# A change to a kernel

A Trainium2 kernel in Tile for eight cores. Each change is traced through the code before it is run; then its result is given, and at the end why.

## The inputs

From the reference program:

~~~python
kernel_name = 'mk_adaln_d1_jaxref_r4_a59ed6'
~~~

The reference program's inputs, by name, type and shape, before any split over the cores:

~~~text
L0_attn_x: bfloat16 [1, 2048, 1024]
L0_attn_A_log: bfloat16 [1024, 16]
L0_attn_D: bfloat16 [1024]
L0_attn_x_proj_w: bfloat16 [64, 1024]
L0_attn_dt_proj_w: bfloat16 [1024, 32]
L0_attn_dt_proj_b: bfloat16 [1024]
L0_ffn_gate_w: bfloat16 [2752, 1024]
L0_ffn_up_w: bfloat16 [2752, 1024]
L0_ffn_down_w: bfloat16 [1024, 2752]
L0_ffn_gate_a: bfloat16 [16, 1024]
L0_ffn_gate_b: bfloat16 [2752, 16]
L0_ffn_up_a: bfloat16 [16, 1024]
L0_ffn_up_b: bfloat16 [2752, 16]
L0_ffn_down_a: bfloat16 [16, 2752]
L0_ffn_down_b: bfloat16 [1024, 16]
L0_c: bfloat16 [1, 1024]
L0_wmod: bfloat16 [1024, 6144]
~~~

## The kernel

This version passes the check below. Lines that stand in the diff are not repeated here, as marked.

~~~python
import concourse.bass as bass
import concourse.tile as tile
from concourse import mybir
from concourse.masks import make_identity
BF = mybir.dt.bfloat16
F32 = mybir.dt.float32
ALU = mybir.AluOpType
ACT = mybir.ActivationFunctionType
AX = mybir.AxisListType
GROUPS = [list(range(8))]
MESH = ("core_a", "core_b", "hbm")
D = 1024
NT = 2048
NS = 16
HO = 344
# ... lines 16 to 22 stand in the diff
        "L0_attn_D": (MESH,),
        "L0_attn_dt_proj_w": (MESH, None),
        "L0_attn_dt_proj_b": (MESH,),
        "L0_ffn_gate_w": (MESH, None),
        "L0_ffn_up_w": (MESH, None),
        "L0_ffn_gate_b": (MESH, None),
        "L0_ffn_up_b": (MESH, None),
        "L0_ffn_down_w": (None, MESH),
        "L0_ffn_down_a": (None, MESH),
    }
def kernel(tc, ins, outs):
    nc = tc.nc
    pid = nc.partition_id()
    x = ins["L0_attn_x"]
    wmod = ins["L0_wmod"]
    out = outs[0]
    cst = tc.tile_pool(name="cst", bufs=1)
    scn = tc.tile_pool(name="scn", bufs=2)
# ... lines 41 to 49 stand in the diff
        Aneg = cst.tile([128, NS], F32, name="Aneg")
        dtb = cst.tile([128, 1], F32, name="dtb")
# ... lines 52 to 63 stand in the diff
        nc.sync.dma_start(out=cT[:], in_=ins["L0_c"][0, :].rearrange("(p k) -> p k", p=128))
        xn = pro.tile([128, 2, D], BF, name="xn")
        for a in range(2):
            nc.sync.dma_start(out=xn[:, a, :], in_=x[0, bass.ds(pid * 256 + 128 * a, 128), :])
        wm = pro.tile([128, 8, 256], BF, name="wm")
        nc.scalar.dma_start(out=wm[:], in_=wmod[:, bass.ds(pid * 256, 256)].rearrange("(p k) c -> p k c", p=128))
        wx = pro.tile([64, D], BF, name="wx")
        nc.sync.dma_start(out=wx[:], in_=ins["L0_attn_x_proj_w"][:, :])
        wg = pro.tile([128, 4, 8, 128], BF, name="wg")
        for j in range(1):
            nc.scalar.dma_start(out=wg[:, j], in_=wmod[:, bass.ds(pid * 128 + 2048 + 1024 * j, 128)].rearrange("(p k) c -> p k c", p=128))
        al = pro.tile([128, NS], BF, name="al")
        dd = pro.tile([128, 1], BF, name="dd")
        dw = pro.tile([128, 32], BF, name="dw")
        db_ = pro.tile([128, 1], BF, name="db_")
        nc.gpsimd.dma_start(out=dw[:], in_=ins["L0_attn_dt_proj_w"][:, :])
        nc.gpsimd.dma_start(out=db_[:], in_=ins["L0_attn_dt_proj_b"][:].rearrange("(p o) -> p o", o=1))
# ... lines 81 to 87 stand in the diff
        sc = pro.tile([128, 8], BF, name="sc")
        nc.scalar.activation(th[:], cT[:], ACT.Tanh, scale=0.5)
        nc.vector.tensor_scalar(th[:], th[:], 0.5, 0.5, ALU.mult, ALU.add)
        nc.vector.tensor_tensor(sc[:], th[:], cT[:], ALU.mult)
        mp = psp.tile([128, 2], F32, name="mp", tag="sm")
        for j in range(2):
            for k in range(8):
                nc.tensor.matmul(mp[:, j:j + 1], wm[:, k, 128 * j:128 * j + 128], sc[:, k:k + 1], start=(k == 0), stop=(k == 7))
        ms = pro.tile([128, 2], F32, name="ms")
        nc.vector.tensor_copy(ms[:], mp[:])
        mg = pro.tile([128, 8, 2], F32, name="mg")
        with tc.collective(replica_groups=GROUPS, shared_outs=[mg[:]], sems=1) as cc:
            inc = cc.remote_dma_broadcast_einops(mg[:], ms[:], remote_sem=cc.sems[0], repeat="R p f -> S p R f")
            cc.wait_inc(cc.sems[0], inc, acquire=[mg[:]])
        xh = pro.tile([128, 2, D], BF, name="xh")
        xhT = pro.tile([128, 8, 256], BF, name="xhT")
        for a in range(2):
            st = pro.tile([128, 2, 6], F32, name="st", tag="st", bufs=2)
            mv = pro.tile([128, 2], F32, name="mv", tag="mv", bufs=2)
            rs = pro.tile([128, 1], F32, name="rs", tag="rs", bufs=2)
            for q in range(2):
                nc.vector.bn_stats(st[:, q, :], xn[:, a, 512 * q:512 * q + 512])
            nc.vector.bn_aggr(mv[:], st[:])
            nc.vector.tensor_scalar(rs[:], mv[:, 1:2], EPS, None, ALU.add)
            nc.gpsimd.tensor_tensor(rs[:], rs[:], mhalf[:], ALU.pow)
            nc.vector.tensor_scalar(xh[:, a, :], xn[:, a, :], mv[:, 0:1], rs[:], ALU.subtract, ALU.mult)
        for k2 in range(4):
            hp = psp.tile([128, 2, 2, 128], BF, name="hp", tag="gu", bufs=3)
            for k in range(2):
                for a in range(2):
                    nc.tensor.transpose(hp[:, k, a, :], xh[:, a, 256 * k2 + 128 * k:256 * k2 + 128 * k + 128], ident[:])
            dst = xhT[:, 2 * k2:2 * k2 + 2, :]
            src = hp[:].rearrange("p k a t -> p k (a t)")
            if k2 % 2 == 0:
                nc.vector.tensor_copy(dst, src)
            else:
                nc.scalar.copy(dst, src)
        xhTo = pro.tile([128, 8, 256], BF, name="xhTo")
        with tc.collective(replica_groups=GROUPS, shared_outs=[xhTo[:]], sems=1, stream="a") as cc:
# ... lines 127 to 137 stand in the diff
        nc.scalar.activation(Aneg[:], al[:], ACT.Exp)
        nc.gpsimd.tensor_scalar(Aneg[:], Aneg[:], -1.0, None, ALU.mult)
        nc.gpsimd.tensor_copy(dtb[:], db_[:])
        mall = mg[:].rearrange("p r j -> p (r j)")
        ca1 = pro.tile([128, 8], F32, name="ca1")
        sab = pro.tile([128, 8], BF, name="sab")
        nc.vector.tensor_scalar(ca1[:], mall[:, 8:16], 1.0, None, ALU.add)
        nc.vector.tensor_copy(sab[:], mall[:, 0:8])
        wxs = pro.tile([128, 8, 64], BF, name="wxs")
        nc.vector.tensor_tensor(wxs[:], wxT[:], ca1[:].rearrange("p k -> p k ()").to_broadcast([128, 8, 64]), ALU.mult)
        xb = psp.tile([64, 1], F32, name="xb", tag="sm")
        for k in range(8):
# ... lines 150 to 164 stand in the diff
            sg = pro.tile([128, 8], F32, name="sg", tag="sg", bufs=2)
            nc.vector.tensor_scalar(sg[:, :n], src, 0.0, None, ALU.is_ge)
            nc.vector.tensor_scalar(sg[:, :n], sg[:, :n], 2.0 * half, -1.0 * half, ALU.mult, ALU.add)
            ng = pro.tile([128, 8], F32, name="ng", tag="ng", bufs=2)
            nc.vector.tensor_scalar(ng[:, :n], src, -1.0, 0.25, ALU.mult, ALU.max)
            nc.vector.tensor_tensor(dst, src, ng[:, :n], ALU.max)
            nc.vector.tensor_tensor(dst, dst, sg[:, :n], ALU.mult)
        gp_ = psp.tile([128, 1], F32, name="gap", tag="sm")
        for k in range(8):
            nc.tensor.matmul(gp_[:], wg[:, 0, k, :], sc[:, k:k + 1], start=(k == 0), stop=(k == 7))
        gas = pro.tile([128, 1], F32, name="gas")
        nc.vector.tensor_copy(gas[:], gp_[:])
        clamp(gao[:], gas[:], 1, 1.0)
        gaD = pro.tile([128, 1], F32, name="gaD")
        nc.vector.tensor_tensor(gaD[:], gao[:], dd[:], ALU.mult)
        nc.vector.tensor_scalar(dgD[:], ident[:], gaD[:], None, ALU.mult)
        sao = pro.tile([128, 2], F32, name="sao")
        nc.vector.tensor_copy(sao[:, 0:1], mall[:, bass.ds(pid, 1)])
        nc.vector.tensor_scalar(sao[:, 1:2], mall[:, bass.ds(pid + 8, 1)], 1.0, None, ALU.add)
        xf = xhTo[:].rearrange("p r t -> p (r t)")
# ... lines 185 to 401 stand in the diff
~~~

## The check

Each version is built for the chip and then run in the instruction-level simulator with its race detector on. The run must end, and the outputs must be finite and agree with the reference within bounds. A version can fail by a data race, a semaphore race, a deadlock, NaN or inf, wrong values, a read of memory that it has not written, or a refusal by the build. The simulator fills memory that was never written with NaN and refuses most reads of bytes that still belong to an earlier tile. Tile gives a tile its slot at its first write; tiles of one tag take their slots in the order in which the code first writes them, while other ready work may be reordered; a deadlock over slots is found when the kernel is built.

## Change 1, to the kernel above

~~~diff
--- before.py
+++ after.py
@@ -16,7 +16,7 @@
 HS = [128, 128, 88]
 EPS = 1e-5
 CHUNKS = [512, 512, 512, 256, 256]
-POOL_HC = (1, 3, 6)
+DVE_HC = (6, 7, 14, 15)
 def input_shard_spec():
     return {
         "L0_attn_A_log": (MESH, None),
@@ -41,9 +41,9 @@
     psp = tc.tile_pool(name="psp", bufs=1, space=bass.MemoryType.PSUM)
     with cst as cst, scn as scn, psp as psp:
         ident = cst.tile([128, 128], BF, name="ident")
-        ones = cst.tile([128, 128], BF, name="ones")
         onec = cst.tile([128, 1], BF, name="onec")
         mhalf = cst.tile([128, 1], F32, name="mhalf")
+        hn = cst.tile([128, NS, 512], BF, name="hn")
         hTo = cst.tile([128, NT], BF, name="hTo")
         xcol = cst.tile([128, 16, 128], BF, name="xcol")
         dt = cst.tile([128, NT], F32, name="dt")
@@ -52,12 +52,13 @@
         gao = cst.tile([128, 1], F32, name="gao")
         sbo = cst.tile([128, 1], F32, name="sbo")
         cbo = cst.tile([128, 1], F32, name="cbo")
+        BT = cst.tile([128, 16, NS], BF, name="BT")
         dgD = cst.tile([128, 128], BF, name="dgD")
         Er = cst.tile([128, D], BF, name="Er")
         gT = cst.tile([128, 8, HO], BF, name="gT")
         uT = cst.tile([128, 8, HO], BF, name="uT")
         dT = cst.tile([128, 3, D], BF, name="dT")
-        bc_dram = nc.dram_tensor("bc_dram", [32, 8, 256], BF)
+        bc_dram = nc.dram_tensor("bc_dram", [16, 8, 256], BF)
         pro_cm = tc.tile_pool(name="pro", bufs=1)
         pro = pro_cm.__enter__()
         cT = pro.tile([128, 8], BF, name="cT")
@@ -81,7 +82,6 @@
         nc.gpsimd.dma_start(out=al[:], in_=ins["L0_attn_A_log"][:, :])
         nc.gpsimd.dma_start(out=dd[:], in_=ins["L0_attn_D"][:].rearrange("(p o) -> p o", o=1))
         make_identity(nc, ident[:])
-        nc.vector.memset(ones[:], 1.0)
         nc.vector.memset(onec[:], 1.0 / 1024)
         nc.vector.memset(mhalf[:], -0.5)
         th = pro.tile([128, 8], F32, name="th")
@@ -127,11 +127,11 @@
             inc = cc.remote_dma_broadcast_einops(xhTo[:], xhT[:], remote_sem=cc.sems[0], rearrange="R p S f -> S p R f")
             cc.wait_inc(cc.sems[0], inc, acquire=[xhTo[:]])
         wxT = pro.tile([128, 8, 64], BF, name="wxT")
-        wxp = psp.tile([128, 8, 64], BF, name="wxp", tag="dn", bufs=2)
+        wxp = psp.tile([128, 8, 64], BF, name="wxp", tag="gu", bufs=3)
         for k in range(8):
             nc.tensor.transpose(wxp[:, k, :], wx[:, 128 * k:128 * k + 128], ident[0:64, 0:64])
         nc.scalar.copy(wxT[:], wxp[:])
-        dwp = psp.tile([32, 128], BF, name="dwp", tag="dn", bufs=2)
+        dwp = psp.tile([32, 128], BF, name="dwp", tag="gu", bufs=3)
         nc.tensor.transpose(dwp[:], dw[:], ident[:])
         dwT = pro.tile([32, 128], BF, name="dwT")
         nc.scalar.copy(dwT[:], dwp[:])
@@ -150,15 +150,15 @@
             nc.tensor.matmul(xb[:], wxT[:, k, :], sab[:, k:k + 1], start=(k == 0), stop=(k == 7))
         xbs = pro.tile([64, 1], F32, name="xbs")
         nc.vector.tensor_copy(xbs[:], xb[:])
-        xpp = psp.tile([64, 256], F32, name="xpp", tag="dn", bufs=2)
+        xpp = psp.tile([64, 256], F32, name="xpp", tag="gu", bufs=3)
         for k in range(8):
             nc.tensor.matmul(xpp[:], wxs[:, k, :], xhT[:, k, :], start=(k == 0), stop=(k == 7))
         xps = pro.tile([64, 256], BF, name="xps")
         nc.scalar.activation(xps[:], xpp[:], ACT.Identity, bias=xbs[:])
-        xpd = pro.tile([32, 8, 256], BF, name="xpd")
+        xpd = pro.tile([48, 8, 256], BF, name="xpd")
         with tc.collective(replica_groups=GROUPS, shared_outs=[xpd[:], bc_dram[:]], sems=2, stream="b") as cc:
-            inc = cc.remote_dma_broadcast_einops(xpd[:], xps[0:32, :], remote_sem=cc.sems[0], repeat="R p f -> S p R f")
-            inc2 = cc.remote_dma_broadcast_einops(bc_dram[:], xps[32:64, :], remote_sem=cc.sems[1], repeat="R p f -> S p R f")
+            inc = cc.remote_dma_broadcast_einops(xpd[:], xps[0:48, :], remote_sem=cc.sems[0], repeat="R p f -> S p R f")
+            inc2 = cc.remote_dma_broadcast_einops(bc_dram[:], xps[48:64, :], remote_sem=cc.sems[1], repeat="R p f -> S p R f")
             cc.wait_inc(cc.sems[0], inc, acquire=[xpd[:]])
             cc.wait_inc(cc.sems[1], inc2, acquire=[bc_dram[:]])
         def clamp(dst, src, n, half):
@@ -185,217 +185,380 @@
         for q in range(4):
             nc.vector.tensor_scalar(hTo[:, 512 * q:512 * q + 512], xf[:, 512 * q:512 * q + 512], sao[:, 1:2], sao[:, 0:1], ALU.mult, ALU.add)
         xd = xpd[:].rearrange("p r t -> p (r t)")
+        for q in range(2):
+            btp = psp.tile([128, 8, NS], BF, name="btp", tag="sm")
+            for b in range(8):
+                t_ = (8 * q + b) * 128
+                nc.tensor.transpose(btp[:, b, :], xd[32:48, t_:t_ + 128], ident[32:48, 32:48])
+            nc.vector.tensor_copy(BT[:, 8 * q:8 * q + 8, :], btp[:])
         for q in range(4):
             dp = psp.tile([128, 512], F32, name="dp", tag="gu", bufs=3)
-            nc.tensor.matmul(dp[:], dwT[:], xd[:, 512 * q:512 * q + 512], start=True, stop=True)
+            nc.tensor.matmul(dp[:], dwT[:], xd[0:32, 512 * q:512 * q + 512], start=True, stop=True)
             nc.scalar.activation(dt[:, 512 * q:512 * q + 512], dp[:], ACT.Softplus, bias=dtb[:])
-        def held(t):
-            nc.gpsimd.tensor_copy(t, xpd[0:1, 0, 0:1])
-        held(xcol[0:1, 0, 0:1])
-        nc.sync.dma_start(out=xcol[:], in_=x[0, :, bass.ds(pid * 128, 128)].rearrange("(b p) d -> p b d", p=128))
         bcv = bc_dram[:].rearrange("k r t -> k (r t)")
-        prev = {}
-        def scan(t0, T):
+        NCH = len(CHUNKS)
+        T0 = [sum(CHUNKS[:c]) for c in range(NCH)]
+        events = []
+        state = {"ffn": None}
+        def at(t, fn):
+            events.append((t, len(events), fn))
+        def run_until(t):
+            while events:
+                events.sort(key=lambda e: (e[0], e[1]))
+                if events[0][0] > t:
+                    return
+                events.pop(0)[2]()
+        us, uts, dgs, cts, ans, hcs, zs = {}, {}, {}, {}, {}, {}, {}
+        def load_c(c, q):
+            t0, T = T0[c], CHUNKS[c]
+            ct = scn.tile([128, 4, 512], BF, name="Ct", tag="Ct", bufs=4)
+            nc.sync.dma_start(out=ct[:, :, :T], in_=bcv[4 * q:4 * q + 4, t0:t0 + T].rearrange("n t -> () n t").to_broadcast([128, 4, T]))
+            cts[c, q] = ct
+        def make_u(c):
+            t0, T = T0[c], CHUNKS[c]
             u = scn.tile([128, 512], BF, name="u", tag="u")
             nc.vector.scalar_tensor_tensor(u[:, :T], dt[:, t0:t0 + T], gao[:], hTo[:, t0:t0 + T], ALU.mult, ALU.mult)
-            z = psp.tile([128, 512], F32, name="z", tag="z", bufs=2)
-            nc.tensor.matmul(z[:, :T], dgD[:], hTo[:, t0:t0 + T], start=True, stop=False, skip_group_check=True)
-            Bt = Ct = None
-            for i in range(NS // 2):
-                if i % 2 == 0:
-                    n0 = 2 * i
-                    Bt = scn.tile([128, 4, 512], BF, name="Bt", tag="Bt", bufs=3)
-                    Ct = scn.tile([128, 4, 512], BF, name="Ct", tag="Ct", bufs=3)
-                    for h in range(2):
-                        nc.sync.dma_start(out=Bt[:, 2 * h:2 * h + 2, :T], in_=bcv[n0 + 2 * h:n0 + 2 * h + 2, t0:t0 + T].rearrange("n t -> () n t").to_broadcast([128, 2, T]))
-                        nc.sync.dma_start(out=Ct[:, 2 * h:2 * h + 2, :T], in_=bcv[16 + n0 + 2 * h:18 + n0 + 2 * h, t0:t0 + T].rearrange("n t -> () n t").to_broadcast([128, 2, T]))
-                j = 2 * (i % 2)
-                an = scn.tile([128, 2, 512], F32, name="an", tag="an", bufs=3)
-                bn = scn.tile([128, 2, 512], BF, name="bn", tag="bn", bufs=3)
-                hn = scn.tile([128, 2, 512], BF, name="hn", tag=f"hn{i}", bufs=2)
-                hc = scn.tile([128, 2, 512], BF, name="hc", tag="hc", bufs=3)
-                for e in range(2):
-                    n = 2 * i + e
-                    nc.scalar.activation(an[:, e, :T], dt[:, t0:t0 + T], ACT.Exp, scale=Aneg[:, n:n + 1])
-                    nc.gpsimd.tensor_tensor(bn[:, e, :T], u[:, :T], Bt[:, j + e, :T], ALU.mult)
-                    init = prev[n] if prev.get(n) is not None else 0.0
-                    nc.vector.tensor_tensor_scan(hn[:, e, :T], an[:, e, :T], bn[:, e, :T], init, ALU.mult, ALU.add)
-                    prev[n] = hn[:, e, T - 1:T]
-                if i in POOL_HC:
-                    for e in range(2):
-                        nc.gpsimd.tensor_tensor(hc[:, e, :T], hn[:, e, :T], Ct[:, j + e, :T], ALU.mult)
-                else:
-                    nc.vector.tensor_tensor(hc[:, :, :T], hn[:, :, :T], Ct[:, j:j + 2, :T], ALU.mult)
-                for e in range(2):
-                    nc.tensor.matmul(z[:, :T], ident[:], hc[:, e, :T], start=False, stop=False, skip_group_check=True)
-            for b in range(T // 128):
-                nc.tensor.matmul(z[:, 128 * b:128 * b + 128], xcol[:, t0 // 128 + b, :], ident[:], start=False, stop=(b == T // 128 - 1), skip_group_check=True)
-            return z
-        def ffn_part(t0, T, z):
+            us[c] = u
+        def make_ut(c):
+            nb = CHUNKS[c] // 128
+            utp = psp.tile([128, 4, 128], BF, name="utp", tag="sm")
+            for b in range(nb):
+                nc.tensor.transpose(utp[:, b, :], us[c][:, 128 * b:128 * b + 128], ident[:])
+            ut = scn.tile([128, 4, 128], BF, name="ut", tag="ut")
+            nc.scalar.copy(ut[:, :nb], utp[:, :nb])
+            uts[c] = ut
+        def make_dg(c, b):
+            db = scn.tile([128, NS, 128], BF, name="db", tag="db", bufs=8)
+            nc.gpsimd.affine_select(out=db[:], in_=BT[:, T0[c] // 128 + b, :].rearrange("p n -> p n ()").to_broadcast([128, NS, 128]), pattern=[[0, NS], [-1, 128]], base=0, channel_multiplier=1, compare_op=ALU.is_equal, fill=0.0)
+            dgs[c, b] = db
+        def exp_(c, n):
+            t0, T = T0[c], CHUNKS[c]
+            an = scn.tile([128, 512], F32, name="an", tag="an", bufs=5)
+            nc.scalar.activation(an[:, :T], dt[:, t0:t0 + T], ACT.Exp, scale=Aneg[:, n:n + 1])
+            ans[c, n] = an
+        bps = {}
+        def mul_b(c, n):
+            nb = CHUNKS[c] // 128
+            bp = psp.tile([128, 512], F32, name="bp", tag="b", bufs=3)
+            for b in range(nb):
+                nc.tensor.matmul(bp[:, 128 * b:128 * b + 128], uts[c][:, b, :], dgs[c, b][:, n, :], start=True, stop=True, skip_group_check=True)
+            bps[c, n] = bp
+        def scan_(c, n):
+            T = CHUNKS[c]
+            init = hn[:, n, CHUNKS[c - 1] - 1:CHUNKS[c - 1]] if c else 0.0
+            nc.vector.tensor_tensor_scan(hn[:, n, :T], ans[c, n][:, :T], bps[c, n][:, :T], init, ALU.mult, ALU.add)
+        def mul_c(c, n):
+            T = CHUNKS[c]
+            ct = cts[c, n // 4]
+            if n in DVE_HC:
+                if n % 2:
+                    hc = scn.tile([128, 2, 512], BF, name="hcv", tag="hcv", bufs=2)
+                    nc.vector.tensor_tensor(hc[:, :, :T], hn[:, n - 1:n + 1, :T], ct[:, n % 4 - 1:n % 4 + 1, :T], ALU.mult)
+                    hcs[c, n - 1], hcs[c, n] = hc[:, 0, :T], hc[:, 1, :T]
+            else:
+                hc = scn.tile([128, 512], BF, name="hc", tag="hc", bufs=6)
+                nc.gpsimd.tensor_tensor(hc[:, :T], hn[:, n, :T], ct[:, n % 4, :T], ALU.mult)
+                hcs[c, n] = hc[:, :T]
+        def sum_z(c, n):
+            t0, T = T0[c], CHUNKS[c]
             nb = T // 128
-            x1 = ffn.tile([128, 512], BF, name="x1", tag="x1", bufs=2)
-            sq = ffn.tile([128, 512], BF, name="sq", tag="sq", bufs=1)
-            nc.scalar.copy(x1[:, :T], z[:, :T])
-            nc.scalar.activation(sq[:, :T], z[:, :T], ACT.Square)
-            sp = psp.tile([128, 4, 2], F32, name="sp", tag="sm")
-            for b in range(nb):
-                nc.tensor.matmul(sp[:, b, 0:1], x1[:, 128 * b:128 * b + 128], onec[:], start=True, stop=True, skip_group_check=True)
-                nc.tensor.matmul(sp[:, b, 1:2], sq[:, 128 * b:128 * b + 128], onec[:], start=True, stop=True, skip_group_check=True)
-            ss = ffn.tile([128, 4, 2], F32, name="ss", tag="ss", bufs=2)
-            nc.vector.tensor_copy(ss[:, :nb], sp[:, :nb])
-            sg = ffn.tile([128, 64], F32, name="sg", tag="sg", bufs=2)
-            sg = sg[:, :16 * nb].rearrange("p (r b f) -> p r b f", r=8, b=nb)
-            with tc.collective(replica_groups=GROUPS, shared_outs=[sg[:]], sems=1, stream="s") as cc:
-                inc = cc.remote_dma_broadcast_einops(sg[:], ss[:, :nb], remote_sem=cc.sems[0], repeat="R p b f -> S p R b f")
-                cc.wait_inc(cc.sems[0], inc, acquire=[sg[:]])
-            sr = ffn.tile([128, 4, 2], F32, name="sr", tag="sr", bufs=1)
-            nc.vector.tensor_reduce(sr[:, :nb], sg.rearrange("p r b f -> p b f r"), AX.X, ALU.add)
-            m2 = ffn.tile([128, 4], F32, name="m2", tag="m2", bufs=1)
-            nc.vector.tensor_tensor(m2[:, :nb], sr[:, :nb, 0], sr[:, :nb, 0], ALU.mult)
-            rn = ffn.tile([128, 2, 4], F32, name="rn", tag="rn", bufs=1)
-            nc.vector.scalar_tensor_tensor(m2[:, :nb], sr[:, :nb, 1], EPS, m2[:, :nb], ALU.add, ALU.subtract)
-            nc.gpsimd.tensor_tensor(rn[:, 0, :nb], m2[:, :nb], mhalf[:].to_broadcast([128, nb]), ALU.pow)
-            nc.vector.scalar_tensor_tensor(rn[:, 1, :nb], sr[:, :nb, 0], -1.0, rn[:, 0, :nb], ALU.mult, ALU.mult)
-            dg = ffn.tile([128, 2, 4, 128], BF, name="dg", tag="dg", bufs=1)
-            for j in range(2):
+            if n == 0:
+                zs[c] = psp.tile([128, 512], F32, name="z", tag="z", bufs=1)
+            z = zs[c]
+            nc.tensor.matmul(z[:, :T], ident[:], hcs[c, n], start=(n == 0), stop=False, skip_group_check=True)
+            if n == NS - 1:
+                nc.tensor.matmul(z[:, :T], dgD[:], hTo[:, t0:t0 + T], start=False, stop=False, skip_group_check=True)
                 for b in range(nb):
-                    nc.vector.tensor_scalar(dg[:, j, b, :], ident[:], rn[:, j, b:b + 1], None, ALU.mult)
-            h2 = ffn.tile([128, 512], BF, name="h2", tag="h2", bufs=2)
-            t1 = ffn.tile([128, 512], F32, name="t1", tag="t1", bufs=1)
-            rb = psp.tile([128, 512], F32, name="rb", tag="dn", bufs=2)
-            nb_ = psp.tile([128, 512], F32, name="nb", tag="dn", bufs=2)
-            nc.tensor.matmul(rb[:, :T], ones[:], dg[:, 0, :nb].rearrange("p b t -> p (b t)"), start=True, stop=True)
-            nc.tensor.matmul(nb_[:, :T], ones[:], dg[:, 1, :nb].rearrange("p b t -> p (b t)"), start=True, stop=True)
-            nc.vector.tensor_tensor(t1[:, :T], x1[:, :T], rb[:, :T], ALU.mult)
-            nc.vector.tensor_tensor(t1[:, :T], t1[:, :T], nb_[:, :T], ALU.add)
-            nc.scalar.activation(h2[:, :T], t1[:, :T], ACT.Identity, bias=sbo[:], scale=cbo[:])
-            ha = ffn.tile([128, 8 * 512], BF, name="ha", tag="ha", bufs=1)
-            ha = ha[:, :8 * T].rearrange("p (r t) -> p r t", r=8)
-            with tc.collective(replica_groups=GROUPS, shared_outs=[ha[:]], sems=1, stream="h") as cc:
-                inc = cc.remote_dma_broadcast_einops(ha[:], h2[:, :T], remote_sem=cc.sems[0], repeat="R p f -> S p R f")
-                cc.wait_inc(cc.sems[0], inc, acquire=[ha[:]])
-            hid = ffn.tile([128, 3, 512], BF, name="hid", tag="hid", bufs=1)
+                    nc.tensor.matmul(z[:, 128 * b:128 * b + 128], xcol[:, t0 // 128 + b, :], ident[:], start=False, stop=(b == nb - 1), skip_group_check=True)
+        def plan_ffn(c, now):
+            ffn = state["ffn"]
+            T = CHUNKS[c]
+            t0 = T0[c]
+            nb = T // 128
+            f = T / 512
+            z = zs[c]
+            v = {}
+            def stats():
+                x1 = ffn.tile([128, 512], BF, name="x1", tag="x1", bufs=3)
+                sq = ffn.tile([128, 512], BF, name="sq", tag="sq", bufs=1)
+                nc.scalar.copy(x1[:, :T], z[:, :T])
+                nc.scalar.activation(sq[:, :T], z[:, :T], ACT.Square)
+                sp = psp.tile([128, 4, 2], F32, name="sp", tag="sm")
+                for b in range(nb):
+                    nc.tensor.matmul(sp[:, b, 0:1], x1[:, 128 * b:128 * b + 128], onec[:], start=True, stop=True, skip_group_check=True)
+                    nc.tensor.matmul(sp[:, b, 1:2], sq[:, 128 * b:128 * b + 128], onec[:], start=True, stop=True, skip_group_check=True)
+                v["x1"], v["sp"] = x1, sp
+            def stats2():
+                ss = ffn.tile([128, 4, 2], F32, name="ss", tag="ss", bufs=2)
+                nc.vector.tensor_copy(ss[:, :nb], v["sp"][:, :nb])
+                sg = ffn.tile([128, 64], F32, name="sg", tag="sg", bufs=2)
+                sg = sg[:, :16 * nb].rearrange("p (r b f) -> p r b f", r=8, b=nb)
+                with tc.collective(replica_groups=GROUPS, shared_outs=[sg], sems=1, stream="s") as cc:
+                    inc = cc.remote_dma_broadcast_einops(sg, ss[:, :nb], remote_sem=cc.sems[0], repeat="R p b f -> S p R b f")
+                    cc.wait_inc(cc.sems[0], inc, acquire=[sg])
+                v["sg"] = sg
+            def norm1():
+                sr = ffn.tile([128, 4, 2], F32, name="sr", tag="sr", bufs=1)
+                nc.vector.tensor_reduce(sr[:, :nb], v["sg"].rearrange("p r b f -> p b f r"), AX.X, ALU.add)
+                m2 = ffn.tile([128, 4], F32, name="m2", tag="m2", bufs=1)
+                nc.vector.tensor_tensor(m2[:, :nb], sr[:, :nb, 0], sr[:, :nb, 0], ALU.mult)
+                rn = ffn.tile([128, 4], F32, name="rn", tag="rn", bufs=1)
+                nc.vector.scalar_tensor_tensor(m2[:, :nb], sr[:, :nb, 1], EPS, m2[:, :nb], ALU.add, ALU.subtract)
+                nc.gpsimd.tensor_tensor(rn[:, :nb], m2[:, :nb], mhalf[:].to_broadcast([128, nb]), ALU.pow)
+                v["sr"], v["rn"] = sr, rn
+            def norm2():
+                sr, rn = v["sr"], v["rn"]
+                rnb = ffn.tile([128, 2, 4], BF, name="rnb", tag="rnb", bufs=1)
+                nc.vector.tensor_copy(rnb[:, 0, :nb], rn[:, :nb])
+                nc.vector.scalar_tensor_tensor(rnb[:, 1, :nb], sr[:, :nb, 0], -1.0, rn[:, :nb], ALU.mult, ALU.mult)
+                rb = psp.tile([128, 512], F32, name="rb", tag="gu", bufs=3)
+                nb_ = psp.tile([128, 512], F32, name="nb", tag="gu", bufs=3)
+                for j, ps in enumerate((rb, nb_)):
+                    for b in range(nb):
+                        nc.tensor.matmul(ps[:, 128 * b:128 * b + 128], rnb[:, j, b:b + 1].to_broadcast([128, 128]), ident[:], start=True, stop=True, skip_group_check=True)
+                v["rb"], v["nb"] = rb, nb_
+            def norm3():
+                h2 = ffn.tile([128, 512], BF, name="h2", tag="h2", bufs=2)
+                t1 = ffn.tile([128, 512], F32, name="t1", tag="t1", bufs=1)
+                nc.vector.tensor_tensor(t1[:, :T], v["x1"][:, :T], v["rb"][:, :T], ALU.mult)
+                nc.vector.tensor_tensor(t1[:, :T], t1[:, :T], v["nb"][:, :T], ALU.add)
+                nc.scalar.activation(h2[:, :T], t1[:, :T], ACT.Identity, bias=sbo[:], scale=cbo[:])
+                v["h2"] = h2
+            def gather():
+                ha = ffn.tile([128, 8 * 512], BF, name="ha", tag="ha", bufs=2)
+                ha = ha[:, :8 * T].rearrange("p (r t) -> p r t", r=8)
+                with tc.collective(replica_groups=GROUPS, shared_outs=[ha], sems=1, stream="h") as cc:
+                    inc = cc.remote_dma_broadcast_einops(ha, v["h2"][:, :T], remote_sem=cc.sems[0], repeat="R p f -> S p R f")
+                    cc.wait_inc(cc.sems[0], inc, acquire=[ha])
+                v["ha"] = ha
+                v["hid"] = ffn.tile([128, 3, 512], BF, name="hid", tag="hid", bufs=2)
+            def mm(k3, W, key):
+                m, c0 = HS[k3], 128 * k3
+                ps = psp.tile([128, 512], F32, name="g" + key, tag="gu", bufs=3)
+                for k in range(8):
+                    nc.tensor.matmul(ps[:m, :T], W[:, k, c0:c0 + m], v["ha"][:, k, :], start=(k == 0), stop=(k == 7))
+                v[key, k3] = ps
+            def act_g(k3):
+                m = HS[k3]
+                tn = ffn.tile([128, 512], BF, name="tn", tag="tn", bufs=2)
+                nc.scalar.activation(tn[:m, :T], v["g", k3][:m, :T], ACT.Tanh, scale=0.5)
+                nc.vector.scalar_tensor_tensor(tn[:m, :T], tn[:m, :T], 1.0, v["g", k3][:m, :T], ALU.add, ALU.mult)
+                v["t", k3] = tn
+            def act_u(k3):
+                m = HS[k3]
+                uu = ffn.tile([128, 512], BF, name="uu", tag="uu", bufs=2)
+                nc.scalar.copy(uu[:m, :T], v["u", k3][:m, :T])
+                nc.vector.tensor_tensor(v["hid"][:m, k3, :T], v["t", k3][:m, :T], uu[:m, :T], ALU.mult)
+            def down(b, hh):
+                if b == 0 and hh == 0:
+                    v["pt"] = ffn.tile([128, 4, D], BF, name="pt", tag="pt", bufs=2)
+                dp = psp.tile([128, 512], F32, name="dpp", tag="gu", bufs=3)
+                nc.tensor.matmul(dp[:], v["x1"][:, 128 * b:128 * b + 128], Er[:, 512 * hh:512 * hh + 512], start=True, stop=False)
+                for k3 in range(3):
+                    m = HS[k3]
+                    nc.tensor.matmul(dp[:], v["hid"][:m, k3, 128 * b:128 * b + 128], dT[:m, k3, 512 * hh:512 * hh + 512], start=False, stop=(k3 == 2))
+                v["d", b, hh] = dp
+            def evac(b, hh):
+                nc.scalar.copy(v["pt"][:, b, 512 * hh:512 * hh + 512], v["d", b, hh][:])
+            def scatter():
+                pt = v["pt"][:, :nb]
+                ro = ffn.tile([16, 4, D], BF, name="ro", tag="ro", bufs=1)
+                ro = ro[:, :nb]
+                with tc.collective(replica_groups=GROUPS, shared_outs=[ro], shared_ins=[pt], sems=1, stream="r") as cc:
+                    inc = cc.remote_dma_broadcast_einops(ro, pt, remote_sem=cc.sems[0], reduce="R (S i) b f -> S i b f", op=ALU.add)
+                    cc.wait_inc(cc.sems[0], inc, acquire=[ro], acquire_for_writing=[pt])
+                v["ro"] = ro
+            def spread():
+                og = ffn.tile([128, 4, D], BF, name="og", tag="og", bufs=1)
+                og = og[:, :nb]
+                with tc.collective(replica_groups=GROUPS, shared_outs=[og], sems=1, stream="o") as cc:
+                    inc = cc.remote_dma_broadcast_einops(og, v["ro"], remote_sem=cc.sems[0], repeat="R i b f -> S (R i) b f")
+                    cc.wait_inc(cc.sems[0], inc, acquire=[og])
+                v["og"] = og
+            def store():
+                nc.sync.dma_start(out=out[0, t0:t0 + T, :].rearrange("(b p) d -> p b d", p=128), in_=v["og"])
+            stats()
+            at(now + 1.6, stats2)
+            at(now + 5.0, norm1)
+            at(now + 6.2, norm2)
+            at(now + 7.2, norm3)
+            at(now + 9.0, gather)
+            t = max(now + 11.5 + 2.9 * f, state.get("pe", 0.0))
+            q = 2.5 * f
             for k3 in range(3):
-                m = HS[k3]
-                c0 = 128 * k3
-                gp = psp.tile([128, 512], F32, name="gp", tag="gu", bufs=3)
-                up = psp.tile([128, 512], F32, name="up", tag="gu", bufs=3)
-                for ps, W in ((gp, gT), (up, uT)):
-                    for k in range(8):
-                        nc.tensor.matmul(ps[:m, :T], W[:, k, c0:c0 + m], ha[:, k, :], start=(k == 0), stop=(k == 7))
-                tn = ffn.tile([128, 512], BF, name="tn", tag="tn", bufs=2)
-                us = ffn.tile([128, 512], BF, name="us", tag="us", bufs=2)
-                nc.scalar.activation(tn[:m, :T], gp[:m, :T], ACT.Tanh, scale=0.5)
-                nc.scalar.copy(us[:m, :T], up[:m, :T])
-                nc.vector.scalar_tensor_tensor(tn[:m, :T], tn[:m, :T], 1.0, gp[:m, :T], ALU.add, ALU.mult)
-                nc.vector.tensor_tensor(hid[:m, k3, :T], tn[:m, :T], us[:m, :T], ALU.mult)
-            pt = ffn.tile([128, 4, D], BF, name="pt", tag="pt", bufs=1)
-            pt = pt[:, :nb]
+                at(t, lambda k3=k3: mm(k3, gT, "g"))
+                at(t + q, lambda k3=k3: act_g(k3))
+                at(t + q, lambda k3=k3: mm(k3, uT, "u"))
+                at(t + 2 * q, lambda k3=k3: act_u(k3))
+                t += 2 * q
+            t += 1.2
             for b in range(nb):
                 for hh in range(2):
-                    dp = psp.tile([128, 512], F32, name="dpp", tag="dn", bufs=2)
-                    nc.tensor.matmul(dp[:], x1[:, 128 * b:128 * b + 128], Er[:, 512 * hh:512 * hh + 512], start=True, stop=False)
-                    for k3 in range(3):
-                        m = HS[k3]
-                        nc.tensor.matmul(dp[:], hid[:m, k3, 128 * b:128 * b + 128], dT[:m, k3, 512 * hh:512 * hh + 512], start=False, stop=(k3 == 2))
-                    nc.scalar.copy(pt[:, b, 512 * hh:512 * hh + 512], dp[:])
-            ro = ffn.tile([16, 4, D], BF, name="ro", tag="ro", bufs=1)
-            ro = ro[:, :nb]
-            with tc.collective(replica_groups=GROUPS, shared_outs=[ro[:]], shared_ins=[pt[:]], sems=1, stream="r") as cc:
-                inc = cc.remote_dma_broadcast_einops(ro[:], pt[:], remote_sem=cc.sems[0], reduce="R (S i) b f -> S i b f", op=ALU.add)
-                cc.wait_inc(cc.sems[0], inc, acquire=[ro[:]], acquire_for_writing=[pt[:]])
-            og = ffn.tile([128, 4, D], BF, name="og", tag="og", bufs=1)
-            og = og[:, :nb]
-            with tc.collective(replica_groups=GROUPS, shared_outs=[og[:]], sems=1, stream="o") as cc:
-                inc = cc.remote_dma_broadcast_einops(og[:], ro[:], remote_sem=cc.sems[0], repeat="R i b f -> S (R i) b f")
-                cc.wait_inc(cc.sems[0], inc, acquire=[og[:]])
-            nc.sync.dma_start(out=out[0, t0:t0 + T, :].rearrange("(b p) d -> p b d", p=128), in_=og[:])
-        def prep():
-            for j in range(1, 4):
-                held(wg[0:1, j, 0, 0:1])
-                nc.sync.dma_start(out=wg[:, j], in_=wmod[:, bass.ds(pid * 128 + 2048 + 1024 * j, 128)].rearrange("(p k) c -> p k c", p=128))
-            raw = []
-            for nm in ("gate", "up"):
+                    at(t, lambda b=b, hh=hh: down(b, hh))
+                    at(t + 1.3, lambda b=b, hh=hh: evac(b, hh))
+                    t += 1.25
+            state["pe"] = t
+            t = max(t + 2.0, state.get("ro", 0.0))
+            at(t, scatter)
+            t += 2.5 + 5.8 * f
+            t = max(t, state.get("og", 0.0))
+            at(t, spread)
+            state["ro"] = t + 0.1
+            t += 2.0 + 2.9 * f
+            at(t, store)
+            state["og"] = t + 0.1
+        p = {}
+        def late_loads():
+            p["raw"] = []
+            p["la"] = []
+            gub = p["gub"] = pro.tile([128, 2, 3, 16], BF, name="gub")
+            for j, nm in enumerate(("gate", "up")):
                 t = pro.tile([128, 3, D], BF, name="raw_" + nm)
-                held(t[0:1, 0, 0:1])
-                held(t[0:1, 2, 0:1])
                 src = ins[f"L0_ffn_{nm}_w"]
                 nc.sync.dma_start(out=t[:, 0:2], in_=src[0:256, :].rearrange("(k p) d -> p k d", p=128))
                 nc.sync.dma_start(out=t[0:88, 2, :], in_=src[256:344, :])
-                raw.append(t)
-            rawd = pro.tile([128, 8, HO], BF, name="rawd")
-            held(rawd[0:1, 0, 0:1])
+                p["raw"].append(t)
+                src = ins[f"L0_ffn_{nm}_b"]
+                la = pro.tile([16, D], BF, name=f"la{j}")
+                nc.sync.dma_start(out=gub[:, j, 0:2, :], in_=src[0:256, :].rearrange("(k p) r -> p k r", p=128))
+                nc.sync.dma_start(out=gub[0:88, j, 2, :], in_=src[256:344, :])
+                nc.sync.dma_start(out=la[:], in_=ins[f"L0_ffn_{nm}_a"][:, :])
+                p["la"].append(la)
+            for j in range(1, 4):
+                nc.sync.dma_start(out=wg[:, j], in_=wmod[:, bass.ds(pid * 128 + 2048 + 1024 * j, 128)].rearrange("(p k) c -> p k c", p=128))
+            rawd = p["rawd"] = pro.tile([128, 8, HO], BF, name="rawd")
             nc.sync.dma_start(out=rawd[:], in_=ins["L0_ffn_down_w"][:, :].rearrange("(k p) h -> p k h", p=128))
-            gub = pro.tile([128, 2, 3, 16], BF, name="gub")
-            la = [pro.tile([16, D], BF, name=f"la{j}") for j in range(2)]
-            for j, nm in enumerate(("gate", "up")):
-                src = ins[f"L0_ffn_{nm}_b"]
-                nc.gpsimd.dma_start(out=gub[:, j, 0:2, :], in_=src[0:256, :].rearrange("(k p) r -> p k r", p=128))
-                nc.gpsimd.dma_start(out=gub[0:88, j, 2, :], in_=src[256:344, :])
-                nc.gpsimd.dma_start(out=la[j][:], in_=ins[f"L0_ffn_{nm}_a"][:, :])
-            lda = pro.tile([16, HO], BF, name="lda")
-            nc.gpsimd.dma_start(out=lda[:], in_=ins["L0_ffn_down_a"][:, :])
-            ldb = pro.tile([128, 8, 16], BF, name="ldb")
-            nc.gpsimd.dma_start(out=ldb[:], in_=ins["L0_ffn_down_b"][:, :].rearrange("(k p) r -> p k r", p=128))
-            nc.gpsimd.memset(Er[:], 0.0)
-            nc.vector.tensor_copy(Er[:, bass.ds(pid * 128, 128)], ident[:])
+            lda = p["lda"] = pro.tile([16, HO], BF, name="lda")
+            nc.sync.dma_start(out=lda[:], in_=ins["L0_ffn_down_a"][:, :])
+            ldb = p["ldb"] = pro.tile([128, 8, 16], BF, name="ldb")
+            nc.sync.dma_start(out=ldb[:], in_=ins["L0_ffn_down_b"][:, :].rearrange("(k p) r -> p k r", p=128))
+            nc.sync.dma_start(out=xcol[:], in_=x[0, :, bass.ds(pid * 128, 128)].rearrange("(b p) d -> p b d", p=128))
+        def lora_t():
+            gbT = p["gbT"] = pro.tile([16, 2, HO], BF, name="gbT")
+            bp = psp.tile([16, 2, 3, 128], BF, name="bpp", tag="sm")
+            for j in range(2):
+                for k in range(3):
+                    m = HS[k]
+                    nc.tensor.transpose(bp[:, j, k, :m], p["gub"][:m, j, k, :], ident[:m, :m])
+            for j in range(2):
+                nc.scalar.copy(gbT[:, j, :], bp[:, j].rearrange("p k t -> p (k t)")[:, :HO])
+        def w_in(j, k):
+            wp = psp.tile([128, 512], F32, name="wp", tag="gu", bufs=3)
+            nc.tensor.matmul(wp[:, :HO], p["la"][j][:, 128 * k:128 * k + 128], p["gbT"][:, j, :], start=True, stop=False, skip_group_check=True)
+            for h in range(3):
+                m = HS[h]
+                nc.tensor.matmul(wp[:, 128 * h:128 * h + m], p["raw"][j][:m, h, 128 * k:128 * k + 128], ident[:m, :m], start=False, stop=(h == 2), skip_group_check=True)
+            p["w", j, k] = wp
+        def w_in2(j, k):
+            nc.scalar.copy((gT, uT)[j][:, k, :], p["w", j, k][:, :HO])
+        def late_mod():
             lp = psp.tile([128, 3], F32, name="lp", tag="sm")
             for j in range(3):
                 for k in range(8):
                     nc.tensor.matmul(lp[:, j:j + 1], wg[:, j + 1, k, :], sc[:, k:k + 1], start=(k == 0), stop=(k == 7))
+            p["lp"] = lp
+        def late_mod2():
             lms = pro.tile([128, 3], F32, name="lms")
-            nc.vector.tensor_copy(lms[:], lp[:])
+            nc.vector.tensor_copy(lms[:], p["lp"][:])
             nc.vector.tensor_copy(sbo[:], lms[:, 0:1])
             nc.vector.tensor_scalar(cbo[:], lms[:, 1:2], 1.0, None, ALU.add)
             gbo = pro.tile([128, 1], F32, name="gbo")
             clamp(gbo[:], lms[:, 2:3], 1, 0.5)
-            gba = pro.tile([128, 8, 1], F32, name="gba")
+            gba = p["gba"] = pro.tile([128, 8, 1], F32, name="gba")
             with tc.collective(replica_groups=GROUPS, shared_outs=[gba[:]], sems=1, stream="c") as cc:
                 inc = cc.remote_dma_broadcast_einops(gba[:], gbo[:], remote_sem=cc.sems[0], repeat="R p f -> S p R f")
                 cc.wait_inc(cc.sems[0], inc, acquire=[gba[:]])
-            dgb = pro.tile([128, 8, 128], BF, name="dgb")
+        def late_mod3():
+            dgb = p["dgb"] = pro.tile([128, 8, 128], BF, name="dgb")
             for k in range(8):
-                nc.vector.tensor_scalar(dgb[:, k, :], ident[:], gba[:, k, :], None, ALU.mult)
-            gbT = pro.tile([16, 2, HO], BF, name="gbT")
-            bp = psp.tile([16, 2, 3, 128], BF, name="bp", tag="sm")
-            for j in range(2):
-                for k in range(3):
-                    m = HS[k]
-                    nc.tensor.transpose(bp[:, j, k, :m], gub[:m, j, k, :], ident[:m, :m])
-            for j in range(2):
-                nc.vector.tensor_copy(gbT[:, j, :], bp[:, j].rearrange("p k t -> p (k t)")[:, :HO])
-            for j, own in enumerate((gT, uT)):
-                for k in range(8):
-                    wp = psp.tile([128, 512], F32, name="wp", tag="gu", bufs=3)
-                    nc.tensor.matmul(wp[:, :HO], la[j][:, 128 * k:128 * k + 128], gbT[:, j, :], start=True, stop=False, skip_group_check=True)
-                    for h in range(3):
-                        m = HS[h]
-                        nc.tensor.matmul(wp[:, 128 * h:128 * h + m], raw[j][:m, h, 128 * k:128 * k + 128], ident[:m, :m], start=False, stop=(h == 2), skip_group_check=True)
-                    if k % 2 == 0:
-                        nc.scalar.copy(own[:, k, :], wp[:, :HO])
-                    else:
-                        nc.scalar.copy(own[:, k, :], wp[:, :HO])
-            dbT = pro.tile([16, 8, 128], BF, name="dbT")
+                nc.vector.tensor_scalar(dgb[:, k, :], ident[:], p["gba"][:, k, :], None, ALU.mult)
+            dbT = p["dbT"] = pro.tile([16, 8, 128], BF, name="dbT")
             for q in range(2):
                 dbp = psp.tile([16, 4, 128], F32, name="dbp", tag="gu", bufs=3)
                 for k in range(4):
-                    nc.tensor.matmul(dbp[:, k, :], ldb[:, 4 * q + k, :], dgb[:, 4 * q + k, :], start=True, stop=True, skip_group_check=True)
+                    nc.tensor.matmul(dbp[:, k, :], p["ldb"][:, 4 * q + k, :], dgb[:, 4 * q + k, :], start=True, stop=True, skip_group_check=True)
                 nc.scalar.copy(dbT[:, 4 * q:4 * q + 4, :], dbp[:])
+        def w_out(h, q):
+            m = HS[h]
+            wp = psp.tile([128, 512], F32, name="wp2", tag="gu", bufs=3)
+            nc.tensor.matmul(wp[:m, :], p["lda"][:, 128 * h:128 * h + m], p["dbT"][:, 4 * q:4 * q + 4, :].rearrange("p k t -> p (k t)"), start=True, stop=False, skip_group_check=True)
+            for k in range(4):
+                nc.tensor.matmul(wp[:m, 128 * k:128 * k + 128], p["rawd"][:, 4 * q + k, 128 * h:128 * h + m], p["dgb"][:, 4 * q + k, :], start=False, stop=(k == 3), skip_group_check=True)
+            p["wd", h, q] = wp
+        def w_out2(h, q):
+            m = HS[h]
+            nc.scalar.copy(dT[:m, h, 512 * q:512 * q + 512], p["wd", h, q][:m, :])
+        def plan_prep():
+            late_loads()
+            at(12.0, lora_t)
+            t = 12.6
+            for j in range(2):
+                for k in range(8):
+                    at(t, lambda j=j, k=k: w_in(j, k))
+                    at(t + 1.2, lambda j=j, k=k: w_in2(j, k))
+                    t += 0.75
+            at(18.0, late_mod)
+            at(19.0, late_mod2)
+            at(24.0, late_mod3)
+            t = 25.5
             for h in range(3):
-                m = HS[h]
                 for q in range(2):
-                    wp = psp.tile([128, 512], F32, name="wp2", tag="gu", bufs=3)
-                    nc.tensor.matmul(wp[:m, :], lda[:, 128 * h:128 * h + m], dbT[:, 4 * q:4 * q + 4, :].rearrange("p k t -> p (k t)"), start=True, stop=False, skip_group_check=True)
-                    for k in range(4):
-                        nc.tensor.matmul(wp[:m, 128 * k:128 * k + 128], rawd[:, 4 * q + k, 128 * h:128 * h + m], dgb[:, 4 * q + k, :], start=False, stop=(k == 3), skip_group_check=True)
-                    nc.scalar.copy(dT[:m, h, 512 * q:512 * q + 512], wp[:m, :])
-        z = scan(0, CHUNKS[0])
-        prep()
-        pro_cm.__exit__(None, None, None)
-        with tc.tile_pool(name="ffn", bufs=1, reuse_waits="tile") as ffn:
-            t0 = 0
-            for c, T in enumerate(CHUNKS):
-                if c > 0:
-                    z = scan(t0, T)
-                ffn_part(t0, T, z)
-                t0 += T
+                    at(t, lambda h=h, q=q: w_out(h, q))
+                    at(t + 1.2, lambda h=h, q=q: w_out2(h, q))
+                    t += 0.8
+        with tc.manual_schedule():
+            nc.gpsimd.memset(Er[:], 0.0)
+            nc.gpsimd.tensor_copy(Er[:, bass.ds(pid * 128, 128)], ident[:])
+            make_u(0)
+            make_ut(0)
+            for b in range(CHUNKS[0] // 128):
+                make_dg(0, b)
+            for q in range(4):
+                load_c(0, q)
+            plan_prep()
+            steps = [(c, n) for c in range(NCH) for n in range(NS)]
+            for g in range(3):
+                exp_(*steps[g])
+            mul_b(*steps[0])
+            mul_b(*steps[1])
+            LAG = 3
+            now = 0.0
+            zdone = 0
+            def flush_z(upto):
+                nonlocal zdone
+                while zdone < upto:
+                    c, n = steps[zdone]
+                    sum_z(c, n)
+                    zdone += 1
+                    if n == NS - 1:
+                        if state["ffn"] is None:
+                            run_until(31.0)
+                            pro_cm.__exit__(None, None, None)
+                            ffn_cm = tc.tile_pool(name="ffn", bufs=1, reuse_waits="tile")
+                            state["cm"], state["ffn"] = ffn_cm, ffn_cm.__enter__()
+                        plan_ffn(c, now)
+            for g, (c, n) in enumerate(steps):
+                d = 1.6 * CHUNKS[c] / 512
+                run_until(now)
+                if c + 1 < NCH:
+                    nbn = CHUNKS[c + 1] // 128
+                    if n == 4:
+                        make_u(c + 1)
+                    if n == 6:
+                        make_ut(c + 1)
+                    if n in (3, 6, 9, 12) and (n - 3) // 3 < nbn:
+                        make_dg(c + 1, (n - 3) // 3)
+                    if n % 4 == 2:
+                        load_c(c + 1, n // 4)
+                if g + 3 < len(steps):
+                    exp_(*steps[g + 3])
+                tail = n in (0, 1) and c > 0
+                flush_z(g + 1 - LAG if n >= LAG or c == 0 else (16 * c if n >= 1 else 16 * c - 2))
+                scan_(c, n)
+                if g + 2 < len(steps):
+                    mul_b(*steps[g + 2])
+                mul_c(c, n)
+                now += d
+            flush_z(len(steps))
+            run_until(1e9)
+            state["cm"].__exit__(None, None, None)
~~~

### Trace

1. Hunks in order.
 - `POOL_HC` becomes `DVE_HC = (6, 7, 14, 15)`.
 - `ones` goes; `hn` [128,16,512] (16 KiB) and `BT` (512 B) enter `cst`. `bc_dram` shrinks to 16 rows.
 - PSUM tag "dn" disappears; `wxp`, `dwp`, `xpp` move to "gu".
 - `xpd` grows to 48 partitions and the broadcast splits at row 48.
 - `btp` transposes fill `BT`; `dp` reads `xd[0:32]`.
 - scan, FFN and prep become functions queued by time under `tc.manual_schedule()`, with new tags "b", "db", "Ct", "ut", "hcv", "an", "hc".

2. PSUM: "sm" 1, "gu" 3, "z" 1, "b" 3 make 8 banks. The largest tile is [128,512] F32, 2 KiB, one bank. `bpp` is 2*3*128*2 = 1536 B. Exactly full, and legal.

3. SBUF: `scn` holds u 2, ut 2, db 8*4=32, Ct 4*4=16, an 5*2=10, hcv 4, hc 6, about 72 KiB. `cst` is near 53 KiB. `ffn` is about 68 KiB (ha 16, pt 16, ro 8, og 8, hid 6, and others); `pro` is similar and not live together with it. About 195 KiB stands against 208 usable, so the margin exceeds 5 KiB.

4. Is the split of `xps` right? Rows 0–31 are dt, 32–47 B, 48–63 C. `xps[0:48]` fills `xpd`, and `xps[48:64]` fills the 16 rows of `bc_dram`. `load_c` reads `bcv[4 * q:4 * q + 4]`, q at most 3, row 15 last. Both semaphores have their own wait. The readers agree.

5. `btp`: `xd[32:48, ...]` with `ident[32:48, 32:48]`. Both operands start at partition 32, a legal row tile, and the identity block is on the diagonal. Output is BF like the input, 16 elements per block, even and aligned, as the Trainium skill's PSUM page asks for 2-byte transposes. `BT[p, block, n]` holds B of token p.

6. Does the diagonal product give u*B? `affine_select` keeps `BT` where p - t = 0 and fills 0 elsewhere, so `db[p,n,t]` is diag(B). `mul_b` contracts `uts[c][:, b, :]` (token by channel) with it: out[d,t] = u[d,t]*B[t,n]. Each 128-column block is a single start/stop matmul, so clearing of bits loses nothing. The values match the former `bn`.

7. `scan_` takes one SBUF and one PSUM tensor, so at most one PSUM input, legal on VectorE. `init` is `hn[:, n, CHUNKS[c-1]-1]`: column 511 for c = 1..3, 255 for c = 4. The output of c = 1 includes column 511. Is it overwritten before being read? The init is a per-partition scalar needed at element 0, whereas column 511 is the last one written. Before that, `mul_c(c-1, n)` has read `hn`; Tile tracks that write-after-read, and it stands 15 steps earlier in code.

8. `mul_c`: n = 6 does nothing; n = 7 multiplies `hn[:, 6:8]` by `ct[:, 2:4]` and sets both `hcs`. `sum_z(c,6)` comes at g = 9, afterwards. At g = 15 sums reach index 12; at n = 0 of the next chunk `16 * c - 2` adds 13; at n = 1, 14 and 15. At n = 3, z of the new chunk begins. With "z" bufs 1, the old z was read by `stats()` in `plan_ffn` at n = 1. No circular wait there. GpSimd touches only SBUF here.

9. Counts of small tags. `an`: exps run to g+3, 4 live of 5. "b": at most 3. "db": 4+4 of 8, the last use of chunk c at g = 16c+13, before the slots are needed again. `hc` at most 3 of 6.

10. "Ct": four slots are filled for chunk 0; at n = 2, `load_c(1, 0)` wants the slot of `ct(0,0)`, whose last reader `mul_c(0, 3)` is written later. A cycle? The load sits on the sync queue; `mul_c(0,3)` is on GpSimd and needs `hn` and `ct(0,0)`, neither behind that load. The sync queue waits and GpSimd moves on. The same holds at n = 10, and at n = 6 and 14 with VectorE in GpSimd's place, since the last readers there are the VectorE products of n = 7 and 15. As real queues this ends; it would be a cycle only if written order were enforced across engines, which the printed lines do not say.

11. "sm" has one slot. `sp` is written in `stats()` and read at now+1.6 in `stats2`, i.e. by n = 3; `make_ut` comes at n = 6. `lp` at 18.0 is read at 19.0, both in the same `run_until(19.2)`. No intruder.

12. "gu": `w_in` steps 0.75 with evacuation after 1.2, 2 live; `w_out` 0.8, also 2. FFN chunk 0: now = 27.2, mm from 41.6, downs 57.8, 59.05, ..., evacuations 59.1, ... Chunk 1: now = 52.8, so `norm2` at 59.0 takes two slots while `down` 0 is live, and `down` 1 at 59.05 is a fourth tile before `evac` 0 at 59.1. Deadlock? PE waits at `down` 1; `evac` 0 is on ScalarE and needs only `down` 0, already issued. ScalarE's earlier work does not depend on `down` 1. It resolves like step 10. Chunk 2: `norm2` 83.8, down 84.0, `norm3` 84.8, 3 live. Chunk 3: `norm2` 96.6 with u0 live, 3. Chunk 4: 108.6 with u2, 3.

13. Other FFN tags. `x1` bufs 3: chunks 2, 3, 4 live at the end. `ha`: chunk 2 is finished at 106.5, chunk 4 gathers at 111.4. `ro` and `og` with one slot are ordered by `state["ro"]` and `state["og"]`, the spread before the next scatter and the store before the next spread. `rnb` and `sr` live between +5.0 and +6.2, chunks at least 12 apart.

14. `norm2`: stationary `rnb` broadcast against `ident` gives rnb[t] on every partition; the diagonal trick with `ones` gave the same, with bf16 rounding likewise. `nb` is -mean*rn.

15. Prep ends at 30.7 and `run_until(31.0)` drains it before `pro_cm.__exit__`. `raw` and `gub` rows 88–127 of the third block are unwritten, and reads use `[:m]` with m = 88. `wg` j = 1..3 is loaded before `late_mod`. `Er` is zeroed then patched on the same engine with Tile's tracking. The removed `held` copies carried only delays; each load's true readers remain tracked.

16. Weighing: arithmetic, spaces and coverage close. The riskiest places are the early slot claims of "Ct" and "gu", closed by `nc.gpsimd.tensor_tensor(hc...)`, `nc.vector.tensor_tensor(hc...)` and `nc.scalar.copy(v["pt"]...)` standing on other queues than the waiting instruction. The forecast is a pass, with a slot deadlock at build as the main alternative.

Verdict before the run: it passes the check (chance of passing: 66 in 100).

### Result

The version passed the check.

## Why change 1 passed

A near version deadlocked:

~~~text
concourse.bass_interp.DeadlockException: Deadlock detected!
Tile pt_2206 (needed by I-2223, InstTensorCopy from kernel.py::362) is waiting for a slot of tag 'pt' (without tag= or offset=, a tile's tag is its name) of pool 'ffn' (bufs=1); all of that tag's slots are held by pt_2134.
Tile dpp_2224 (needed by I-2225, InstMatmult from kernel.py::356) is waiting for a slot of tag 'gu' of pool 'psp' (bufs=3); all of that tag's slots are held by dpp_2207, dpp_2212, dpp_2218.
If the tiles on a line above must be live at the same time, raise bufs= for their tag or give some of them another tag.
[cut]
~~~

From that version to this one:

~~~diff
--- before.py
+++ after.py
@@ -352,5 +352,5 @@
             def down(b, hh):
                 if b == 0 and hh == 0:
-                    v["pt"] = ffn.tile([128, 4, D], BF, name="pt", tag="pt", bufs=1)
+                    v["pt"] = ffn.tile([128, 4, D], BF, name="pt", tag="pt", bufs=2)
                 dp = psp.tile([128, 512], F32, name="dpp", tag="gu", bufs=3)
                 nc.tensor.matmul(dp[:], v["x1"][:, 128 * b:128 * b + 128], Er[:, 512 * hh:512 * hh + 512], start=True, stop=False)
@@ -384,5 +384,5 @@
             at(now + 7.2, norm3)
             at(now + 9.0, gather)
-            t = now + 11.5 + 2.9 * f
+            t = max(now + 11.5 + 2.9 * f, state.get("pe", 0.0))
             q = 2.5 * f
             for k3 in range(3):
@@ -398,10 +398,14 @@
                     at(t + 1.3, lambda b=b, hh=hh: evac(b, hh))
                     t += 1.25
-            t += 2.0
+            state["pe"] = t
+            t = max(t + 2.0, state.get("ro", 0.0))
             at(t, scatter)
             t += 2.5 + 5.8 * f
+            t = max(t, state.get("og", 0.0))
             at(t, spread)
+            state["ro"] = t + 0.1
             t += 2.0 + 2.9 * f
             at(t, store)
+            state["og"] = t + 0.1
         p = {}
         def late_loads():
~~~

The likeliest break is slot order under `tc.manual_schedule()`. In the near version `t = now + 11.5 + 2.9 * f` lets chunk 3 overtake chunk 2. By the code, chunk 2's downs start at 108.2 and its scatter falls at 120.2. Chunk 3's start at 112.05, so its first `evac` is written at 113.35.

That matches the message: `pt_2206` wants the single slot held by `pt_2134`, and by the written order of the downs and evacuations these belong to chunks 3 and 2. ScalarE stops at I-2223, and chunk 2's later evacuations stand behind it. `dpp_2207`, `dpp_2212` and `dpp_2218` keep "gu", so `dpp_2224` waits. Chunk 2 cannot finish its downs, and its scatter cannot free `pt_2134`.

Here `t = max(now + 11.5 + 2.9 * f, state.get("pe", 0.0))` moves chunk 3's FFN matmuls to 120.2, after chunk 2's last down. Its first `evac` is at 130.2, after chunk 2's scatter at 122.2; `bufs=2` adds a slot. By this count either change alone would free `pt` (not run). The `ro` and `og` bounds never bind here, because `state["pe"]` already spaces the chunks: chunk 3's scatter falls at 135.9, after chunk 2's spread at 130.5. In the near version chunk 3's scatter (119.05) precedes chunk 2's spread (128.5) with one `ro` slot, but the printed part of the message does not name `ro`.

The deciding rule, from code and message: nothing that a slot's release needs, here chunk 2's later evacuations, may sit behind that slot's waiter on an engine's queue.

On a chip. No chip run of this version is shown, and a pass in the simulator leaves that open.

The trace in hindsight. The forecast was right. Step 13 decided it only in part: it credits the order of `ro` and `og` to `state["ro"]` and `state["og"]`, which by recount never bind in this version. Its times include `state["pe"]`, but it names neither that bound nor the two `pt` slots, and the near version lacks both. Step 16 names the `pt` copy but credits its queue, not that order.

Step 7 is false in "it stands 15 steps earlier": it is 16 for every n except 6 and 14, whose product is written one step later.

The pass settles step 10, where `Ct` is claimed before its last reader is written, and step 12, where a fourth "gu" tile at 59.05 precedes the `evac` at 59.1. Step 3's totals can be recounted, since every line marked as omitted stands in the diff. Step 1 is false in calling "Ct", "an" and "hc" new tags: the version before the change already has all three.

To carry over. When work of several chunks is queued by computed times under a manual schedule, work out when a shorter chunk overtakes a longer one, and check for each tag that nothing the release needs is written behind the waiter on the same engine.
